# A change to a kernel

A Trainium2 kernel in raw Bass. Each change is traced through the code before it is run; then its result is given, and at the end why.

## The inputs

From the reference program:

~~~python
kernel_name = 'mk_conv_preact_d1_conv_nchw256_r4_664ca6'
_drawn_inputs = setup_inputs
def setup_inputs(seed: int=0):
    np.random.seed(seed)
    _w = jnp.asarray
    def _rec_inputs():
        import jax
        import jax.numpy as jnp
        _gk = jax.random.key(seed)
        x = -0.0003929 + 0.9999 * jax.random.normal(jax.random.fold_in(_gk, 1), (16, 64, 16, 16), jnp.float32)
        return x
    x = _rec_inputs()
    def _L0_conv_setup():
        import jax, jax.numpy as jnp
        import numpy as np
        HEADS = 8
        DIM_HEAD = 16
        DIM = 64
        HIDDEN = HEADS * DIM_HEAD
        EPS = 1e-05
        def group_norm(x, w, b, groups, eps=EPS):
            B, C, H, W = x.shape
            xg = x.reshape(B, groups, C // groups, H, W)
            mu = xg.mean(axis=(2, 3, 4), keepdims=True)
            var = xg.var(axis=(2, 3, 4), keepdims=True)
            xg = (xg - mu) * jax.lax.rsqrt(var + eps)
            x = xg.reshape(B, C, H, W)
            return x * w[None, :, None, None] + b[None, :, None, None]
        key = jax.random.key(seed)
        ks = jax.random.split(key, 4)
        B, H, W = (16, 16, 16)
        x = jax.random.normal(ks[0], (B, DIM, H, W), dtype=jnp.float32)
        qkv_w = jax.random.normal(ks[1], (3 * HIDDEN, DIM), dtype=jnp.float32) * 0.02
        qkv_b = jnp.zeros((3 * HIDDEN,), dtype=jnp.float32)
        out_w = jax.random.normal(ks[2], (DIM, HIDDEN), dtype=jnp.float32) * 0.02
        out_b = jnp.zeros((DIM,), dtype=jnp.float32)
        gn1_w = jnp.ones((DIM,), dtype=jnp.float32)
        gn1_b = jnp.zeros((DIM,), dtype=jnp.float32)
        gn2_w = jnp.ones((DIM,), dtype=jnp.float32)
        gn2_b = jnp.zeros((DIM,), dtype=jnp.float32)
        return {'x': x, 'gn1_w': gn1_w, 'gn1_b': gn1_b, 'qkv_w': qkv_w, 'qkv_b': qkv_b, 'out_w': out_w, 'out_b': out_b, 'gn2_w': gn2_w, 'gn2_b': gn2_b}
    _L0_conv_all = _L0_conv_setup()
    _L0_conv_in = {k: v for k, v in _L0_conv_all.items() if k in ('gn1_w', 'gn1_b', 'qkv_w', 'qkv_b', 'out_w', 'out_b', 'gn2_w', 'gn2_b')}
    del _L0_conv_all
    return {'x': x, 'L0_conv_gn1_w': _L0_conv_in['gn1_w'], 'L0_conv_gn1_b': _L0_conv_in['gn1_b'], 'L0_conv_qkv_w': _L0_conv_in['qkv_w'], 'L0_conv_qkv_b': _L0_conv_in['qkv_b'], 'L0_conv_out_w': _L0_conv_in['out_w'], 'L0_conv_out_b': _L0_conv_in['out_b'], 'L0_conv_gn2_w': _L0_conv_in['gn2_w'], 'L0_conv_gn2_b': _L0_conv_in['gn2_b']}
def setup_inputs(seed=0):
    import zlib
    import numpy as np
    out = dict(_drawn_inputs(seed))
    spreads = {'L0_conv_gn1_w': (1.0, 0.6),
     'L0_conv_gn1_b': (0.0, 0.507),
     'L0_conv_qkv_b': (0.0, 0.1),
     'L0_conv_out_b': (0.0, 0.1),
     'L0_conv_gn2_w': (1.0, 0.2),
     'L0_conv_gn2_b': (0.0, 0.1)}
    factors = {'L0_conv_qkv_w': 3.233}
    for name, (base, spread) in spreads.items():
        noise = np.random.default_rng([zlib.crc32(name.encode()), seed]).standard_normal(out[name].shape)
        drawn = base * np.exp(spread * noise) if base else spread * noise
        out[name] = jnp.asarray(drawn.astype(out[name].dtype))
    for name, factor in factors.items():
        out[name] = (out[name] * factor).astype(out[name].dtype)
    return out
~~~

## The kernel

This version passes the check below.

~~~python
import numpy as np
import concourse.bass as bass
import concourse.mybir as mybir
from contextlib import ExitStack
F32 = mybir.dt.float32
F32R = mybir.dt.float32r
ALU = mybir.AluOpType
ACT = mybir.ActivationFunctionType
AX = mybir.AxisListType
IMAGES, CHANNELS, SIDE = 16, 64, 16
PIX = SIDE * SIDE
HEADS, DIM = 8, 16
HIDDEN = HEADS * DIM
PAIRS = IMAGES // 2
P = 2 * CHANNELS
CHUNKS = PIX // 128
BLOCKS = 2 * CHUNKS
GROUPS = 32
GROUP_CH = CHANNELS // GROUPS
EPS = 1e-5
QSCALE = DIM ** -0.5
FIRST = 2
LOADS = ((0, 2), (2, 5), (5, 8))
DMA = 16
GN1_W, GN1_B, OUT_B, GN2_W, GN2_B, PARAMS = range(6)
CENTER, AVG_IMAGE, HEAD_MASK, MATRICES = range(4)
def attention_kernel(nc, x, params, weights, b_qkv, matrices, out):
    ctx = ExitStack()
    with ctx:
        def sb(name, shape, dt=F32):
            return ctx.enter_context(nc.sbuf_tensor(name, shape, dt))
        def sem(name):
            return ctx.enter_context(nc.semaphore(name))
        x_sb = sb("x_sb", [P, PAIRS, PIX])
        par_avg = sb("par_avg", [P, PARAMS + P])
        par, avg_group = par_avg[:, 0:PARAMS], par_avg[:, PARAMS:PARAMS + P]
        mats = sb("mats", [P, MATRICES, P])
        w_all = sb("w_all", [P, 3 * HIDDEN + CHANNELS])
        w_f, wo_sb = w_all[:, 0:3 * HIDDEN], w_all[:, 3 * HIDDEN:]
        w_hi = sb("w_hi", [P, 3 * HIDDEN], F32R)
        w_lo = sb("w_lo", [P, 3 * HIDDEN], F32R)
        brow = sb("brow", [64, 3 * HIDDEN])
        bsplit = sb("bsplit", [64, 3 * HIDDEN], F32R)
        ones = sb("ones", [64, 512], F32R)
        xstat = sb("xstat", [P, PAIRS, 6])
        xmv = sb("xmv", [P, PAIRS, 2])
        dev = sb("dev", [P, PAIRS])
        dev2 = sb("dev2", [P, PAIRS])
        gvar = sb("gvar", [P, PAIRS])
        pow_in = sb("pow_in", [P, PAIRS, 2])
        rstd = sb("rstd", [P, PAIRS, 2])
        minus_half = sb("minus_half", [P, 2 * PAIRS])
        coef_a = sb("coef_a", [P, PAIRS])
        mean_a = sb("mean_a", [P, PAIRS])
        coef_b = sb("coef_b", [P, PAIRS])
        coef_p = sb("coef_p", [P, PAIRS])
        mean_r = sb("mean_r", [P, PAIRS])
        rest0 = sb("rest0", [P, PAIRS])
        xn = sb("xn", [P, 2, PIX])
        split = sb("split", [P, 2, 2, PIX], F32R)
        xt = sb("xt", [P, 2, 2, PIX], F32R)
        kmx = sb("kmx", [128, BLOCKS * HEADS])
        ek = sb("ek", [128, 2, BLOCKS * HIDDEN])
        tree = sb("tree", [128, BLOCKS * HEADS, 8])
        tree2 = sb("tree2", [128, BLOCKS * HEADS, 4])
        tree3 = sb("tree3", [128, BLOCKS * HEADS, 2])
        ks = sb("ks", [128, 2, BLOCKS * HEADS])
        rks = sb("rks", [128, BLOCKS * HEADS])
        vs = sb("vs", [128, 2, BLOCKS * HIDDEN])
        nqmax = sb("nqmax", [HIDDEN, 2, 2])
        eq = sb("eq", [HIDDEN, 2, 2, PIX])
        qs = sb("qs", [HIDDEN, 2, 2])
        rq = sb("rq", [HIDDEN, 2, 2])
        ctxm = sb("ctxm", [HIDDEN, 2, HIDDEN])
        fold = sb("fold", [HIDDEN, 2, 2, CHANNELS])
        ostat = sb("ostat", [P, 6])
        omv = sb("omv", [P, 2, 2])
        cdev = sb("cdev", [P, 2])
        msq = sb("msq", [P, 2])
        ve = sb("ve", [P, 2])
        orstd = sb("orstd", [P, 2])
        obc = sb("obc", [P, 1])
        tm = sb("tm", [P, 2])
        coef_q = sb("coef_q", [P, 2])
        coef_r = sb("coef_r", [P, 2])
        tt = sb("tt", [P, 2, PIX])
        res = sb("res", [P, 2, PIX])
        def bank(name, shape):
            return ctx.enter_context(nc.psum_tensor(name, shape, F32))
        kv_ps = [bank(f"kv_ps{u}", [128, BLOCKS, 2, HEADS, DIM]) for u in range(2)]
        q_ps = bank("q_ps", [128, 2, PIX])
        c_ps = bank("c_ps", [128, 512])
        o_ps = [bank(f"o_ps{u}", [128, 512]) for u in range(2)]
        MEAN, VAR = PIX, PIX + 1
        ctx_ps = c_ps[:, 0:2 * HIDDEN]
        fold_ps = c_ps[:, 2 * HIDDEN:2 * HIDDEN + 2 * CHANNELS]
        x_in = [sem(f"x_in{n}") for n in range(len(LOADS))]
        par_in, mats_in, w_in, b_in = (sem(n) for n in ("par_in", "mats_in", "w_in", "b_in"))
        b_zero = sem("b_zero")
        ones_ready = sem("ones_ready")
        w_step = sem("w_step")
        w_ready = sem("w_ready")
        b_step = sem("b_step")
        b_ready = sem("b_ready")
        obc_done, obc_ready = sem("obc_done"), sem("obc_ready")
        xstat_ready, xmv_ready, gavg_done = sem("xstat_ready"), sem("xmv_ready"), sem("gavg_done")
        gn_step, pow_ready, rstd_ready = sem("gn_step"), sem("pow_ready"), sem("rstd_ready")
        coef_ready = sem("coef_ready")
        xn_ready, hi_ready, lo_ready = sem("xn_ready"), sem("hi_ready"), sem("lo_ready")
        xt_in = [sem(f"xt_in{u}") for u in range(2)]
        kv_done, q_done = sem("kv_done"), sem("q_done")
        kmax_ready, ksub_ready, kexp_ready = sem("kmax_ready"), sem("ksub_ready"), sem("kexp_ready")
        tree_step = sem("tree_step")
        ksum_ready, rks_ready, vs_ready = sem("ksum_ready"), sem("rks_ready"), sem("vs_ready")
        qmax_ready, qexp_ready, rq_ready = sem("qmax_ready"), sem("qexp_ready"), sem("rq_ready")
        ctx_done, ctxm_ready, fold_done, fold_ready = (
            sem("ctx_done"), sem("ctxm_ready"), sem("fold_done"), sem("fold_ready"))
        out_done, ostat_ready, omv_ready = sem("out_done"), sem("ostat_ready"), sem("omv_ready")
        cen_done, cdev_ready, msq_ready = sem("cen_done"), sem("cdev_ready"), sem("msq_ready")
        var_done, ve_ready, gn2_step, gn2_ready = (
            sem("var_done"), sem("ve_ready"), sem("gn2_step"), sem("gn2_ready"))
        tm_ready = sem("tm_ready")
        tt_ready, res_ready = sem("tt_ready"), sem("res_ready")
        stored = [sem(f"stored{u}") for u in range(2)]
        def at(j, u, lag):
            return 2 * j + u + lag, (u + lag) % 2, j + (u + lag) // 2
        def rows(image):
            return slice(image * CHANNELS, (image + 1) * CHANNELS)
        def there(p):
            return not isinstance(p, int) or 0 <= p < PAIRS
        def wait(eng, semaphore, value):
            if not isinstance(value, int) or value > 0:
                eng.wait_ge(semaphore, value)
        def run_pipeline(eng, step, first, steady, last):
            a, b = steady if LOOPS else (last + 1, last + 1)
            for i in range(first, a):
                step(i // 2, i % 2)
            if b > a:
                with eng.Fori(a // 2, b // 2) as j:
                    for i in (a, a + 1):
                        step(j + (i // 2 - a // 2), i % 2)
            for i in range(b, last + 1):
                step(i // 2, i % 2)
        def of(tensor, p):
            return tensor[:, bass.ds(p, 1)]
        block = ctx.enter_context(nc.Block())
        @block.sync
        def _(sp):
            x_pair = x.rearrange("(p b) c n -> p (b c) n", b=2)
            o_pair = out.rearrange("(p b) c n -> p (b c) n", b=2)
            for n, (a, b) in enumerate(LOADS):
                sp.dma_start(x_sb[:, a:b, :], x_pair[a:b].rearrange("p c n -> c p n")).then_inc(x_in[n], DMA)
            def stack(j, u):
                p, r, h = at(j, u, 2)
                if not there(p):
                    return
                wait(sp, hi_ready, p + 1)
                wait(sp, q_done, p - 1)
                for part in range(2):
                    if part:
                        wait(sp, lo_ready, p + 1)
                    for image in range(2):
                        sp.dma_start(xt[rows(part), r, image, :].bitcast(F32),
                                     split[rows(image), r, part, :].bitcast(F32)).then_inc(xt_in[r], DMA)
            def store(j, u):
                p, r, h = at(j, u, -3)
                if not there(p):
                    return
                wait(sp, res_ready, p + 1)
                sp.dma_start(o_pair[p], res[:, r, :]).then_inc(stored[r], DMA)
            def step(j, u):
                stack(j, u)
                store(j, u)
            run_pipeline(sp, step, -2, (4, 6), PAIRS + 2)
            for u in range(2):
                sp.wait_ge(stored[u], DMA * PAIRS // 2)
        @block.gpsimd
        def _(pool):
            nc.gpsimd.memset(brow[:], 0.0).then_inc(b_zero, 1)
            nc.gpsimd.memset(minus_half[:], -0.5)
            nc.gpsimd.memset(ones[:].bitcast(F32), 1.0).then_inc(ones_ready, 1)
            def group_rstd(g, a, b):
                pool.wait_ge(pow_ready, g + 1)
                nc.gpsimd.tensor_tensor(
                    rstd[:, a:b, :], pow_in[:, a:b, :],
                    minus_half[:, 2 * a:2 * b].rearrange("p (a t) -> p a t", t=2),
                    ALU.pow).then_inc(rstd_ready, 1)
            def low_part(j, u):
                p, r, h = at(j, u, 2)
                if not there(p):
                    return
                wait(pool, hi_ready, p + 1)
                nc.gpsimd.tensor_tensor(split[:, r, 1, :], xn[:, r, :], split[:, r, 0, :].bitcast(F32),
                                        ALU.subtract).then_inc(lo_ready, 1)
            def key_sums(j, u):
                p, r, h = at(j, u, 0)
                if not there(p):
                    return
                wait(pool, kexp_ready, p + 1)
                wait(pool, tree_step, 3 * p)
                e = ek[:, r, :].rearrange("p (g d) -> p g d", d=DIM)
                nc.gpsimd.tensor_tensor(tree[:], e[:, :, 0:8], e[:, :, 8:16], ALU.add).then_inc(tree_step, 1)
                pool.wait_ge(tree_step, 3 * p + 1)
                nc.gpsimd.tensor_tensor(tree2[:], tree[:, :, 0:4], tree[:, :, 4:8],
                                        ALU.add).then_inc(tree_step, 1)
                pool.wait_ge(tree_step, 3 * p + 2)
                wait(pool, ksum_ready, p)
                nc.gpsimd.tensor_tensor(tree3[:], tree2[:, :, 0:2], tree2[:, :, 2:4],
                                        ALU.add).then_inc(tree_step, 1)
                pool.wait_ge(tree_step, 3 * p + 3)
                wait(pool, rks_ready, p - 1)
                nc.gpsimd.tensor_tensor(ks[:, r, :], tree3[:, :, 0], tree3[:, :, 1],
                                        ALU.add).then_inc(ksum_ready, 1)
            def gn2_coefficients(j, u):
                p, r, h = at(j, u, -3)
                if not there(p):
                    return
                wait(pool, ve_ready, p + 1)
                wait(pool, tm_ready, p + 1)
                wait(pool, tt_ready, p - 1)
                nc.gpsimd.tensor_tensor(orstd[:, r:r + 1], ve[:, r:r + 1], minus_half[:, 0:1],
                                        ALU.pow).then_inc(gn2_step, 1)
                pool.wait_ge(gn2_step, 2 * p + 1)
                nc.gpsimd.tensor_tensor(coef_q[:, r:r + 1], orstd[:, r:r + 1], par[:, GN2_W:GN2_W + 1],
                                        ALU.mult).then_inc(gn2_step, 1)
                pool.wait_ge(gn2_step, 2 * p + 2)
                nc.gpsimd.tensor_scalar(coef_r[:, r:r + 1], tm[:, r:r + 1], coef_q[:, r:r + 1],
                                        of(rest0, p), ALU.mult, ALU.add).then_inc(gn2_ready, 1)
            def step(j, u):
                low_part(j, u)
                gn2_coefficients(j, u)
                key_sums(j, u)
            pool.wait_ge(par_in, DMA)
            pool.wait_ge(ones_ready, 1)
            group_rstd(0, 0, FIRST)
            pool.wait_ge(w_step, 2)
            nc.gpsimd.tensor_tensor(w_lo[:], w_f, w_hi[:].bitcast(F32), ALU.subtract).then_inc(w_ready, 1)
            low_part(-1, 0)
            low_part(-1, 1)
            group_rstd(1, FIRST, PAIRS)
            run_pipeline(pool, step, 0, (4, 6), PAIRS + 2)
        @block.scalar
        def _(act):
            act.dma_start(par_avg[:], params).then_inc(par_in, DMA)
            act.dma_start(w_all[:], weights).then_inc(w_in, DMA)
            act.wait_ge(b_zero, 1)
            act.dma_start(brow[0:33:32, :], b_qkv).then_inc(b_in, DMA)
            act.dma_start(mats[:], matrices).then_inc(mats_in, DMA)
            act.preload_act_table(ACT.Exp)
            def split_weights():
                act.wait_ge(w_step, 1)
                nc.scalar.activation(w_hi[:], w_f[:], ACT.Copy).then_inc(w_step, 1)
            def affine(j, u):
                p, r, h = at(j, u, 2)
                if not there(p):
                    return
                wait(act, coef_ready, 1 if isinstance(p, int) and p < FIRST else 2)
                wait(act, lo_ready, p - 1)
                nc.scalar.activation(xn[:, r, :], x_sb[:, p, :], ACT.Identity, bias=of(coef_b, p),
                                     scale=of(coef_a, p)).then_inc(xn_ready, 1)
            def high_part(j, u):
                p, r, h = at(j, u, 2)
                if not there(p):
                    return
                wait(act, xn_ready, p + 1)
                wait(act, xt_in[r], 4 * DMA * h)
                nc.scalar.activation(split[:, r, 0, :], xn[:, r, :], ACT.Copy).then_inc(hi_ready, 1)
            def key_exp(j, u):
                p, r, h = at(j, u, 0)
                if not there(p):
                    return
                wait(act, ksub_ready, p + 1)
                nc.scalar.activation(ek[:, r, :], ek[:, r, :], ACT.Exp).then_inc(kexp_ready, 1)
            def query_exp(j, u):
                p, r, h = at(j, u, 0)
                if not there(p):
                    return
                wait(act, qmax_ready, p + 1)
                wait(act, out_done, p - 1)
                wait(act, rq_ready, p - 1)
                for image in range(2):
                    last = nc.scalar.activation(eq[:, r, image, :], q_ps[:, image, :], ACT.Exp,
                                                bias=nqmax[:, r, image:image + 1],
                                                accum_out=qs[:, r, image:image + 1])
                last.then_inc(qexp_ready, 1)
            def fold_copy(j, u):
                p, r, h = at(j, u, -1)
                if not there(p):
                    return
                wait(act, fold_done, p + 1)
                wait(act, rq_ready, p + 1)
                wait(act, out_done, p - 1)
                for image in range(2):
                    last = nc.scalar.activation(fold[:, r, image, :],
                                                fold_ps[:, image * CHANNELS:(image + 1) * CHANNELS],
                                                ACT.Copy, scale=rq[:, r, image:image + 1])
                last.then_inc(fold_ready, 1)
            def normalise(j, u):
                p, r, h = at(j, u, -3)
                if not there(p):
                    return
                wait(act, gn2_ready, p + 1)
                wait(act, res_ready, p - 1)
                nc.scalar.activation(tt[:, r, :], o_ps[r][:, 0:PIX], ACT.Identity,
                                     bias=coef_r[:, r:r + 1], scale=coef_q[:, r:r + 1]).then_inc(tt_ready, 1)
            def step(j, u):
                affine(j, u)
                high_part(j, u)
                key_exp(j, u)
                normalise(j, u)
                query_exp(j, u)
                fold_copy(j, u)
            split_weights()
            affine(-1, 0)
            high_part(-1, 0)
            affine(-1, 1)
            high_part(-1, 1)
            key_exp(0, 0)
            query_exp(0, 0)
            affine(0, 0)
            high_part(0, 0)
            run_pipeline(act, step, 1, (4, 6), PAIRS + 2)
        @block.tensor
        def _(pe):
            def group_average(g, a, b):
                pe.wait_ge(xmv_ready, g + 1)
                nc.tensor.matmul(o_ps[g][:, 0:2 * (b - a)], avg_group,
                                 xmv[:, a:b, :], start=True, stop=True).then_inc(gavg_done, 1)
            def keys_values(j, u):
                p, r, h = at(j, u, 1)
                if not there(p):
                    return
                wait(pe, xt_in[r], 4 * DMA * (h + 1))
                wait(pe, vs_ready, p - 1)
                for image in range(2):
                    for chunk in range(CHUNKS):
                        nc.tensor.matmul(kv_ps[r][:, image * CHUNKS + chunk, :, :, :], ones[:, 0:128],
                                         bsplit[:, HIDDEN:3 * HIDDEN], start=(chunk == 0), stop=False,
                                         skip_group_check=True)
                    for chunk in range(CHUNKS):
                        pixels = xt[:, r, image, chunk * 128:(chunk + 1) * 128]
                        for w in (w_hi, w_lo):
                            ins = nc.tensor.matmul(kv_ps[r][:, image * CHUNKS + chunk, :, :, :], pixels,
                                                   w[:, HIDDEN:3 * HIDDEN], start=False,
                                                   stop=(chunk == CHUNKS - 1 and w is w_lo),
                                                   skip_group_check=True)
                ins.then_inc(kv_done, 1)
            def queries(j, u):
                p, r, h = at(j, u, 1)
                if not there(p):
                    return
                wait(pe, xt_in[r], 4 * DMA * (h + 1))
                wait(pe, qexp_ready, p)
                nc.tensor.matmul(q_ps[:, :, :], bsplit[:, 0:HIDDEN],
                                 ones[:].rearrange("p (i n) -> p i n", i=2), start=True, stop=False,
                                 skip_group_check=True)
                for w in (w_hi, w_lo):
                    ins = nc.tensor.matmul(q_ps[:, :, :], w[:, 0:HIDDEN], xt[:, r, :, :], start=False,
                                           stop=(w is w_lo), skip_group_check=True)
                ins.then_inc(q_done, 1)
            def context(j, u):
                p, r, h = at(j, u, -1)
                if not there(p):
                    return
                wait(pe, vs_ready, p + 1)
                wait(pe, fold_ready, p)
                for blk in range(BLOCKS):
                    image, chunk = divmod(blk, CHUNKS)
                    cols = slice(blk * HIDDEN, (blk + 1) * HIDDEN)
                    ins = nc.tensor.matmul(ctx_ps[:, image * HIDDEN:(image + 1) * HIDDEN],
                                           vs[:, r, cols], ek[:, r, cols],
                                           start=(blk == 0), stop=(chunk == CHUNKS - 1), skip_group_check=True)
                ins.then_inc(ctx_done, 1)
            def folds(j, u):
                p, r, h = at(j, u, -1)
                if not there(p):
                    return
                wait(pe, ctxm_ready, p + 1)
                for image in range(2):
                    ins = nc.tensor.matmul(fold_ps[:, image * CHANNELS:(image + 1) * CHANNELS],
                                           ctxm[:, image, :], wo_sb[:], start=False, stop=True,
                                           skip_group_check=True)
                ins.then_inc(fold_done, 1)
            def outputs(j, u):
                p, r, h = at(j, u, -2)
                if not there(p):
                    return
                wait(pe, fold_ready, p + 1)
                wait(pe, tt_ready, p - 1)
                for image in range(2):
                    ins = nc.tensor.matmul(o_ps[r][image * CHANNELS:(image + 1) * CHANNELS, 0:PIX],
                                           fold[:, r, image, :], eq[:, r, image, :], start=True, stop=True)
                ins.then_inc(out_done, 1)
            def centre(j, u):
                p, r, h = at(j, u, -2)
                if not there(p):
                    return
                wait(pe, omv_ready, p + 1)
                nc.tensor.matmul(o_ps[r][:, MEAN:MEAN + 1], mats[:, CENTER, :], omv[:, r, 0:1],
                                 start=True, stop=True).then_inc(cen_done, 1)
            def variance(j, u):
                p, r, h = at(j, u, -3)
                if not there(p):
                    return
                wait(pe, msq_ready, p + 1)
                nc.tensor.matmul(o_ps[r][:, VAR:VAR + 1], mats[:, AVG_IMAGE, :], msq[:, r:r + 1],
                                 start=True, stop=True).then_inc(var_done, 1)
            def step(j, u):
                outputs(j, u)
                variance(j, u)
                context(j, u)
                keys_values(j, u)
                folds(j, u)
                centre(j, u)
                queries(j, u)
            pe.wait_ge(par_in, DMA)
            group_average(0, 0, FIRST)
            group_average(1, FIRST, PAIRS)
            pe.wait_ge(mats_in, DMA)
            nc.tensor.matmul(c_ps[:, 0:1], mats[:, CENTER, :], par[:, OUT_B:OUT_B + 1],
                             start=True, stop=True).then_inc(obc_done, 1)
            pe.wait_ge(ones_ready, 1)
            pe.wait_ge(b_ready, 1)
            pe.wait_ge(w_ready, 1)
            keys_values(-1, 1)
            queries(-1, 1)
            keys_values(0, 0)
            queries(0, 0)
            pe.wait_ge(obc_ready, 1)
            run_pipeline(pe, step, 1, (3, 7), PAIRS + 2)
        @block.vector
        def _(dve):
            def channel_stats(g, a, b):
                for n, (first, last) in enumerate(LOADS):
                    for p in range(max(a, first), min(b, last)):
                        dve.wait_ge(x_in[n], DMA)
                        nc.vector.bn_stats(xstat[:, p, :], x_sb[:, p, :]).then_inc(xstat_ready, 1)
                for p in range(a, b):
                    dve.wait_ge(xstat_ready, p + 1)
                    ins = nc.vector.bn_aggr(xmv[:, p, :], xstat[:, p, :])
                ins.then_inc(xmv_ready, 1)
            def group_variance(g, a, b):
                n = b - a
                avg = o_ps[g][:, 0:2 * n].rearrange("p (a t) -> p a t", t=2)
                s = GN_STEPS * g
                dve.wait_ge(gavg_done, g + 1)
                nc.vector.tensor_tensor(dev[:, a:b], xmv[:, a:b, 0], avg[:, :, 0],
                                        ALU.subtract).then_inc(gn_step, 1)
                dve.wait_ge(gn_step, s + 1)
                nc.vector.tensor_tensor(dev2[:, a:b], dev[:, a:b], dev[:, a:b], ALU.mult).then_inc(gn_step, 1)
                dve.wait_ge(gn_step, s + 2)
                nc.vector.tensor_tensor(gvar[:, a:b], dev2[:, a:b], avg[:, :, 1], ALU.add).then_inc(gn_step, 1)
                dve.wait_ge(gn_step, s + 3)
                nc.vector.tensor_scalar(pow_in[:, a:b, 0], gvar[:, a:b], EPS, None, ALU.add)
                nc.vector.tensor_scalar(pow_in[:, a:b, 1], gvar[:, a:b], 1.0 + EPS, EPS * EPS,
                                        ALU.mult, ALU.add).then_inc(pow_ready, 1)
            def group_coefficients(g, a, b):
                n = b - a
                avg = o_ps[g][:, 0:2 * n].rearrange("p (a t) -> p a t", t=2)
                s = GN_STEPS * g
                dve.wait_ge(rstd_ready, g + 1)
                dve.wait_ge(par_in, DMA)
                nc.vector.tensor_scalar(coef_a[:, a:b], rstd[:, a:b, 1], par[:, GN1_W:GN1_W + 1], None,
                                        ALU.mult).then_inc(gn_step, 1)
                nc.vector.tensor_scalar(coef_p[:, a:b], rstd[:, a:b, 0], 1.0, None, ALU.add)
                nc.vector.tensor_tensor(mean_r[:, a:b], rstd[:, a:b, 0], avg[:, :, 0],
                                        ALU.mult).then_inc(gn_step, 1)
                dve.wait_ge(gn_step, s + 5)
                nc.vector.tensor_tensor(mean_a[:, a:b], coef_a[:, a:b], avg[:, :, 0],
                                        ALU.mult).then_inc(gn_step, 1)
                nc.vector.tensor_scalar(rest0[:, a:b], mean_r[:, a:b], -1.0, par[:, GN2_B:GN2_B + 1],
                                        ALU.mult, ALU.add)
                dve.wait_ge(gn_step, s + 6)
                nc.vector.tensor_scalar(coef_b[:, a:b], mean_a[:, a:b], -1.0, par[:, GN1_B:GN1_B + 1],
                                        ALU.mult, ALU.add).then_inc(coef_ready, 1)
            def prepare_weights():
                dve.wait_ge(w_in, DMA)
                nc.vector.tensor_scalar(w_f[:, 0:HIDDEN], w_f[:, 0:HIDDEN], QSCALE, None,
                                        ALU.mult).then_inc(w_step, 1)
            def prepare_bias():
                dve.wait_ge(b_in, DMA)
                nc.vector.tensor_scalar(brow[:, 0:HIDDEN], brow[:, 0:HIDDEN], QSCALE, None,
                                        ALU.mult).then_inc(b_step, 1)
                dve.wait_ge(b_step, 1)
                nc.vector.tensor_copy(bsplit[:], brow[:]).then_inc(b_step, 1)
                dve.wait_ge(b_step, 2)
                nc.vector.tensor_tensor(bsplit[32:33, :], brow[32:33, :], bsplit[32:33, :].bitcast(F32),
                                        ALU.subtract).then_inc(b_ready, 1)
            def keys_of(r):
                return kv_ps[r][:, :, 0, :, :]
            def values_of(r):
                return kv_ps[r][:, :, 1, :, :]
            def per_head(t):
                return t.rearrange("p (b g d) -> p b g d", b=BLOCKS, g=HEADS)
            def spread(t):
                return t.rearrange("p (b g) -> p b g", b=BLOCKS).unsqueeze(3).broadcast_to(
                    [128, BLOCKS, HEADS, DIM])
            def key_max(j, u):
                p, r, h = at(j, u, 0)
                if not there(p):
                    return
                wait(dve, kv_done, p + 1)
                wait(dve, ksub_ready, p)
                nc.vector.tensor_reduce(kmx[:], keys_of(r), AX.X, ALU.max).then_inc(kmax_ready, 1)
            def key_shift(j, u):
                p, r, h = at(j, u, 0)
                if not there(p):
                    return
                wait(dve, kmax_ready, p + 1)
                wait(dve, ctx_done, p - 1)
                nc.vector.tensor_tensor(per_head(ek[:, r, :]), keys_of(r), spread(kmx[:]),
                                        ALU.subtract).then_inc(ksub_ready, 1)
            def query_max(j, u):
                p, r, h = at(j, u, 0)
                if not there(p):
                    return
                wait(dve, q_done, p + 1)
                nc.vector.tensor_reduce(nqmax[:, r, :], q_ps[:, :, :], AX.X, ALU.max,
                                        negate=True).then_inc(qmax_ready, 1)
            def key_norm(j, u):
                p, r, h = at(j, u, -1)
                if not there(p):
                    return
                wait(dve, ksum_ready, p + 1)
                wait(dve, vs_ready, p)
                nc.vector.reciprocal(rks[:], ks[:, r, :]).then_inc(rks_ready, 1)
            def scale_values(j, u):
                p, r, h = at(j, u, -1)
                if not there(p):
                    return
                wait(dve, rks_ready, p + 1)
                wait(dve, ctx_done, p - 1)
                nc.vector.tensor_tensor(per_head(vs[:, r, :]), values_of(r), spread(rks[:]),
                                        ALU.mult).then_inc(vs_ready, 1)
            def mask_context(j, u):
                p, r, h = at(j, u, -1)
                if not there(p):
                    return
                wait(dve, qexp_ready, p + 1)
                wait(dve, fold_ready, p - 1)
                nc.vector.reciprocal(rq[:, r, :], qs[:, r, :]).then_inc(rq_ready, 1)
                wait(dve, ctx_done, p + 1)
                wait(dve, fold_done, p)
                nc.vector.tensor_tensor(ctxm[:], ctx_ps.rearrange("p (i d) -> p i d", i=2),
                                        mats[:, HEAD_MASK, :].unsqueeze(1).broadcast_to([P, 2, HIDDEN]),
                                        ALU.mult).then_inc(ctxm_ready, 1)
            def output_stats(j, u):
                p, r, h = at(j, u, -2)
                if not there(p):
                    return
                wait(dve, out_done, p + 1)
                wait(dve, omv_ready, p)
                nc.vector.bn_stats(ostat[:], o_ps[r][:, 0:PIX]).then_inc(ostat_ready, 1)
            def output_moments_waits(j, u):
                p, r, h = at(j, u, -2)
                if not there(p):
                    return
                wait(dve, ostat_ready, p + 1)
                wait(dve, tm_ready, p - 1)
            def output_moments(j, u):
                p, r, h = at(j, u, -2)
                if not there(p):
                    return
                nc.vector.bn_aggr(omv[:, r, :], ostat[:]).then_inc(omv_ready, 1)
            def deviation(j, u):
                p, r, h = at(j, u, -3)
                if not there(p):
                    return
                wait(dve, obc_ready, 1)
                wait(dve, cen_done, p + 1)
                nc.vector.tensor_tensor(cdev[:, r:r + 1], o_ps[r][:, MEAN:MEAN + 1], obc[:],
                                        ALU.add).then_inc(cdev_ready, 1)
            def squared_deviation(j, u):
                p, r, h = at(j, u, -3)
                if not there(p):
                    return
                wait(dve, cdev_ready, p + 1)
                nc.vector.scalar_tensor_tensor(out=msq[:, r:r + 1], in0=cdev[:, r:r + 1],
                                               scalar=cdev[:, r:r + 1], in1=omv[:, r, 1:2],
                                               op0=ALU.mult, op1=ALU.add).then_inc(msq_ready, 1)
                nc.vector.tensor_tensor(tm[:, r:r + 1], cdev[:, r:r + 1], omv[:, r, 0:1],
                                        ALU.subtract).then_inc(tm_ready, 1)
            def variance_eps(j, u):
                p, r, h = at(j, u, -3)
                if not there(p):
                    return
                wait(dve, var_done, p + 1)
                nc.vector.tensor_scalar(ve[:, r:r + 1], o_ps[r][:, VAR:VAR + 1], EPS, None, ALU.add).then_inc(ve_ready, 1)
            def finish(j, u):
                p, r, h = at(j, u, -3)
                if not there(p):
                    return
                wait(dve, tt_ready, p + 1)
                wait(dve, stored[r], DMA * h)
                nc.vector.scalar_tensor_tensor(out=res[:, r, :], in0=x_sb[:, p, :], scalar=of(coef_p, p),
                                               in1=tt[:, r, :], op0=ALU.mult,
                                               op1=ALU.add).then_inc(res_ready, 1)
            def step(j, u):
                key_max(j, u)
                deviation(j, u)
                key_norm(j, u)
                squared_deviation(j, u)
                scale_values(j, u)
                variance_eps(j, u)
                key_shift(j, u)
                query_max(j, u)
                mask_context(j, u)
                output_stats(j, u)
                output_moments_waits(j, u)
                finish(j, u)
                output_moments(j, u)
            channel_stats(0, 0, FIRST)
            group_variance(0, 0, FIRST)
            prepare_weights()
            prepare_bias()
            group_coefficients(0, 0, FIRST)
            channel_stats(1, FIRST, PAIRS)
            group_variance(1, FIRST, PAIRS)
            dve.wait_ge(obc_done, 1)
            nc.vector.tensor_copy(obc[:], c_ps[:, 0:1]).then_inc(obc_ready, 1)
            step(0, 0)
            group_coefficients(1, FIRST, PAIRS)
            run_pipeline(dve, step, 1, (4, 8), PAIRS + 2)
GN_STEPS = 6
LOOPS = True
def kernel(**inputs):
    import concourse.bacc as bacc
    from concourse.bass_utils import run_bass_kernel_spmd
    arr = {k: np.ascontiguousarray(v) for k, v in inputs.items()}
    names = ("gn1_w", "gn1_b", "out_b", "gn2_w", "gn2_b")
    params = np.stack([np.concatenate([arr["L0_conv_" + n]] * 2) for n in names], axis=1)
    c = np.arange(P)
    group = (c[:, None] // GROUP_CH == c[None, :] // GROUP_CH) / GROUP_CH
    image = (c[:, None] // CHANNELS == c[None, :] // CHANNELS) / CHANNELS
    heads = c[:, None] // DIM == c[None, :] // DIM
    matrices = np.stack([np.eye(P) - image, image, heads], axis=1).astype(np.float32)
    data = {
        "x": arr["x"].reshape(IMAGES, CHANNELS, PIX),
        "params": np.concatenate([params, group.astype(np.float32)], axis=1),
        "weights": np.concatenate([np.concatenate([arr["L0_conv_qkv_w"].T] * 2), arr["L0_conv_out_w"].T], axis=1),
        "b_qkv": np.stack([arr["L0_conv_qkv_b"]] * 2),
        "matrices": matrices,
    }
    nc = bacc.Bacc("TRN2", target_bir_lowering=False, num_devices=1)
    args = [nc.dram_tensor(n + "_dram", a.shape, mybir.dt.from_np(a.dtype), kind="ExternalInput").ap()
            for n, a in data.items()]
    out = nc.dram_tensor("out_dram", (IMAGES, CHANNELS, PIX), F32, kind="ExternalOutput").ap()
    attention_kernel(nc, *args, out)
    r = run_bass_kernel_spmd(nc, [{n + "_dram": a for n, a in data.items()}], core_ids=[0])
    return r.results[0]["out_dram"].reshape(IMAGES, CHANNELS, SIDE, SIDE)
~~~

## The check

Each version is built for the chip and then run in the instruction-level simulator with its race detector on. The run must end, and the outputs must be finite and agree with the reference within bounds. A version can fail by a data race, a semaphore race, a deadlock, NaN or inf, wrong values, a read of memory that it has not written, or a refusal by the build. The simulator fills memory that was never written with NaN and refuses most reads of bytes that still belong to an earlier tile.

## Change 1, to the kernel above

~~~diff
--- before.py
+++ after.py
@@ -19,8 +19,8 @@
 GROUP_CH = CHANNELS // GROUPS
 EPS = 1e-5
 QSCALE = DIM ** -0.5
-FIRST = 2
-LOADS = ((0, 2), (2, 5), (5, 8))
+NORMED = ((0, 1), (1, 3), (3, 8))
+LOADS = ((0, 1), (1, 3), (3, 8))
 DMA = 16
 GN1_W, GN1_B, OUT_B, GN2_W, GN2_B, PARAMS = range(6)
 CENTER, AVG_IMAGE, HEAD_MASK, MATRICES = range(4)
@@ -94,6 +94,7 @@
         MEAN, VAR = PIX, PIX + 1
         ctx_ps = c_ps[:, 0:2 * HIDDEN]
         fold_ps = c_ps[:, 2 * HIDDEN:2 * HIDDEN + 2 * CHANNELS]
+        gavg_banks = (o_ps[0], o_ps[1], c_ps)
         x_in = [sem(f"x_in{n}") for n in range(len(LOADS))]
         par_in, mats_in, w_in, b_in = (sem(n) for n in ("par_in", "mats_in", "w_in", "b_in"))
         b_zero = sem("b_zero")
@@ -128,6 +129,10 @@
             return slice(image * CHANNELS, (image + 1) * CHANNELS)
         def there(p):
             return not isinstance(p, int) or 0 <= p < PAIRS
+        def stacked(p):
+            return not isinstance(p, int) or 1 <= p < PAIRS
+        def stacks(r, h):
+            return h + r - 1
         def wait(eng, semaphore, value):
             if not isinstance(value, int) or value > 0:
                 eng.wait_ge(semaphore, value)
@@ -141,6 +146,8 @@
                         step(j + (i // 2 - a // 2), i % 2)
             for i in range(b, last + 1):
                 step(i // 2, i % 2)
+        def group_of(p):
+            return next(g for g, (a, b) in enumerate(NORMED) if p < b) if isinstance(p, int) else len(NORMED) - 1
         def of(tensor, p):
             return tensor[:, bass.ds(p, 1)]
         block = ctx.enter_context(nc.Block())
@@ -152,13 +159,13 @@
                 sp.dma_start(x_sb[:, a:b, :], x_pair[a:b].rearrange("p c n -> c p n")).then_inc(x_in[n], DMA)
             def stack(j, u):
                 p, r, h = at(j, u, 2)
-                if not there(p):
-                    return
-                wait(sp, hi_ready, p + 1)
+                if not stacked(p):
+                    return
+                wait(sp, hi_ready, p)
                 wait(sp, q_done, p - 1)
                 for part in range(2):
                     if part:
-                        wait(sp, lo_ready, p + 1)
+                        wait(sp, lo_ready, p)
                     for image in range(2):
                         sp.dma_start(xt[rows(part), r, image, :].bitcast(F32),
                                      split[rows(image), r, part, :].bitcast(F32)).then_inc(xt_in[r], DMA)
@@ -171,7 +178,7 @@
             def step(j, u):
                 stack(j, u)
                 store(j, u)
-            run_pipeline(sp, step, -2, (4, 6), PAIRS + 2)
+            run_pipeline(sp, step, -1, (4, 6), PAIRS + 2)
             for u in range(2):
                 sp.wait_ge(stored[u], DMA * PAIRS // 2)
         @block.gpsimd
@@ -179,7 +186,8 @@
             nc.gpsimd.memset(brow[:], 0.0).then_inc(b_zero, 1)
             nc.gpsimd.memset(minus_half[:], -0.5)
             nc.gpsimd.memset(ones[:].bitcast(F32), 1.0).then_inc(ones_ready, 1)
-            def group_rstd(g, a, b):
+            def group_rstd(g):
+                a, b = NORMED[g]
                 pool.wait_ge(pow_ready, g + 1)
                 nc.gpsimd.tensor_tensor(
                     rstd[:, a:b, :], pow_in[:, a:b, :],
@@ -187,9 +195,9 @@
                     ALU.pow).then_inc(rstd_ready, 1)
             def low_part(j, u):
                 p, r, h = at(j, u, 2)
-                if not there(p):
-                    return
-                wait(pool, hi_ready, p + 1)
+                if not stacked(p):
+                    return
+                wait(pool, hi_ready, p)
                 nc.gpsimd.tensor_tensor(split[:, r, 1, :], xn[:, r, :], split[:, r, 0, :].bitcast(F32),
                                         ALU.subtract).then_inc(lo_ready, 1)
             def key_sums(j, u):
@@ -232,12 +240,12 @@
                 key_sums(j, u)
             pool.wait_ge(par_in, DMA)
             pool.wait_ge(ones_ready, 1)
-            group_rstd(0, 0, FIRST)
+            group_rstd(0)
+            group_rstd(1)
             pool.wait_ge(w_step, 2)
             nc.gpsimd.tensor_tensor(w_lo[:], w_f, w_hi[:].bitcast(F32), ALU.subtract).then_inc(w_ready, 1)
-            low_part(-1, 0)
             low_part(-1, 1)
-            group_rstd(1, FIRST, PAIRS)
+            group_rstd(2)
             run_pipeline(pool, step, 0, (4, 6), PAIRS + 2)
         @block.scalar
         def _(act):
@@ -251,19 +259,21 @@
                 act.wait_ge(w_step, 1)
                 nc.scalar.activation(w_hi[:], w_f[:], ACT.Copy).then_inc(w_step, 1)
             def affine(j, u):
-                p, r, h = at(j, u, 2)
-                if not there(p):
-                    return
-                wait(act, coef_ready, 1 if isinstance(p, int) and p < FIRST else 2)
-                wait(act, lo_ready, p - 1)
+                p, r, h = at(j, u, 3)
+                if not there(p):
+                    return
+                wait(act, coef_ready, group_of(p) + 1)
+                wait(act, lo_ready, p - 2)
+                if isinstance(p, int) and p == 2:
+                    wait(act, q_done, 1)
                 nc.scalar.activation(xn[:, r, :], x_sb[:, p, :], ACT.Identity, bias=of(coef_b, p),
                                      scale=of(coef_a, p)).then_inc(xn_ready, 1)
             def high_part(j, u):
-                p, r, h = at(j, u, 2)
-                if not there(p):
+                p, r, h = at(j, u, 3)
+                if not stacked(p):
                     return
                 wait(act, xn_ready, p + 1)
-                wait(act, xt_in[r], 4 * DMA * h)
+                wait(act, xt_in[r], 4 * DMA * stacks(r, h))
                 nc.scalar.activation(split[:, r, 0, :], xn[:, r, :], ACT.Copy).then_inc(hi_ready, 1)
             def key_exp(j, u):
                 p, r, h = at(j, u, 0)
@@ -310,27 +320,33 @@
                 normalise(j, u)
                 query_exp(j, u)
                 fold_copy(j, u)
+            affine(-2, 1)
             split_weights()
             affine(-1, 0)
             high_part(-1, 0)
+            key_exp(0, 0)
+            query_exp(0, 0)
             affine(-1, 1)
             high_part(-1, 1)
-            key_exp(0, 0)
-            query_exp(0, 0)
             affine(0, 0)
             high_part(0, 0)
             run_pipeline(act, step, 1, (4, 6), PAIRS + 2)
         @block.tensor
         def _(pe):
-            def group_average(g, a, b):
+            def warm_up(count):
+                for n in range(count):
+                    nc.tensor.matmul(kv_ps[1][:, 0:2, :, :, :], ones[:, 0:128], ones[:], start=True,
+                                     stop=True)
+            def group_average(g):
+                a, b = NORMED[g]
                 pe.wait_ge(xmv_ready, g + 1)
-                nc.tensor.matmul(o_ps[g][:, 0:2 * (b - a)], avg_group,
+                nc.tensor.matmul(gavg_banks[g][:, 0:2 * (b - a)], avg_group,
                                  xmv[:, a:b, :], start=True, stop=True).then_inc(gavg_done, 1)
             def keys_values(j, u):
                 p, r, h = at(j, u, 1)
-                if not there(p):
-                    return
-                wait(pe, xt_in[r], 4 * DMA * (h + 1))
+                if not stacked(p):
+                    return
+                wait(pe, xt_in[r], 4 * DMA * (stacks(r, h) + 1))
                 wait(pe, vs_ready, p - 1)
                 for image in range(2):
                     for chunk in range(CHUNKS):
@@ -347,9 +363,9 @@
                 ins.then_inc(kv_done, 1)
             def queries(j, u):
                 p, r, h = at(j, u, 1)
-                if not there(p):
-                    return
-                wait(pe, xt_in[r], 4 * DMA * (h + 1))
+                if not stacked(p):
+                    return
+                wait(pe, xt_in[r], 4 * DMA * (stacks(r, h) + 1))
                 wait(pe, qexp_ready, p)
                 nc.tensor.matmul(q_ps[:, :, :], bsplit[:, 0:HIDDEN],
                                  ones[:].rearrange("p (i n) -> p i n", i=2), start=True, stop=False,
@@ -413,24 +429,49 @@
                 folds(j, u)
                 centre(j, u)
                 queries(j, u)
+            def first_products():
+                pe.wait_ge(xn_ready, 1)
+                pe.wait_ge(w_step, 1)
+                for image in range(2):
+                    for chunk in range(CHUNKS):
+                        nc.tensor.matmul(kv_ps[0][:, image * CHUNKS + chunk, :, :, :],
+                                         xn[rows(image), 0, chunk * 128:(chunk + 1) * 128],
+                                         w_f[rows(image), HIDDEN:3 * HIDDEN], start=(chunk == 0), stop=False,
+                                         skip_group_check=True)
+                pe.wait_ge(b_ready, 1)
+                for blk in range(BLOCKS):
+                    ins = nc.tensor.matmul(kv_ps[0][:, blk, :, :, :], ones[:, 0:128],
+                                           bsplit[:, HIDDEN:3 * HIDDEN], start=False,
+                                           stop=(blk % CHUNKS == CHUNKS - 1), skip_group_check=True)
+                ins.then_inc(kv_done, 1)
+                for image in range(2):
+                    nc.tensor.matmul(q_ps[:, image, :], w_f[rows(image), 0:HIDDEN], xn[rows(image), 0, :],
+                                     start=(image == 0), stop=False, skip_group_check=True)
+                nc.tensor.matmul(q_ps[:, :, :], bsplit[:, 0:HIDDEN],
+                                 ones[:].rearrange("p (i n) -> p i n", i=2), start=False, stop=True,
+                                 skip_group_check=True).then_inc(q_done, 1)
+            pe.wait_ge(ones_ready, 1)
+            warm_up(WARM[0])
             pe.wait_ge(par_in, DMA)
-            group_average(0, 0, FIRST)
-            group_average(1, FIRST, PAIRS)
+            group_average(0)
+            group_average(1)
+            warm_up(WARM[1])
+            first_products()
+            group_average(2)
             pe.wait_ge(mats_in, DMA)
-            nc.tensor.matmul(c_ps[:, 0:1], mats[:, CENTER, :], par[:, OUT_B:OUT_B + 1],
+            pe.wait_ge(coef_ready, 1)
+            nc.tensor.matmul(o_ps[0][:, 0:1], mats[:, CENTER, :], par[:, OUT_B:OUT_B + 1],
                              start=True, stop=True).then_inc(obc_done, 1)
-            pe.wait_ge(ones_ready, 1)
-            pe.wait_ge(b_ready, 1)
             pe.wait_ge(w_ready, 1)
-            keys_values(-1, 1)
-            queries(-1, 1)
             keys_values(0, 0)
             queries(0, 0)
+            pe.wait_ge(coef_ready, len(NORMED))
             pe.wait_ge(obc_ready, 1)
             run_pipeline(pe, step, 1, (3, 7), PAIRS + 2)
         @block.vector
         def _(dve):
-            def channel_stats(g, a, b):
+            def channel_stats(g):
+                a, b = NORMED[g]
                 for n, (first, last) in enumerate(LOADS):
                     for p in range(max(a, first), min(b, last)):
                         dve.wait_ge(x_in[n], DMA)
@@ -439,9 +480,9 @@
                     dve.wait_ge(xstat_ready, p + 1)
                     ins = nc.vector.bn_aggr(xmv[:, p, :], xstat[:, p, :])
                 ins.then_inc(xmv_ready, 1)
-            def group_variance(g, a, b):
-                n = b - a
-                avg = o_ps[g][:, 0:2 * n].rearrange("p (a t) -> p a t", t=2)
+            def group_variance(g):
+                a, b = NORMED[g]
+                avg = gavg_banks[g][:, 0:2 * (b - a)].rearrange("p (a t) -> p a t", t=2)
                 s = GN_STEPS * g
                 dve.wait_ge(gavg_done, g + 1)
                 nc.vector.tensor_tensor(dev[:, a:b], xmv[:, a:b, 0], avg[:, :, 0],
@@ -454,9 +495,9 @@
                 nc.vector.tensor_scalar(pow_in[:, a:b, 0], gvar[:, a:b], EPS, None, ALU.add)
                 nc.vector.tensor_scalar(pow_in[:, a:b, 1], gvar[:, a:b], 1.0 + EPS, EPS * EPS,
                                         ALU.mult, ALU.add).then_inc(pow_ready, 1)
-            def group_coefficients(g, a, b):
-                n = b - a
-                avg = o_ps[g][:, 0:2 * n].rearrange("p (a t) -> p a t", t=2)
+            def group_coefficients(g):
+                a, b = NORMED[g]
+                avg = gavg_banks[g][:, 0:2 * (b - a)].rearrange("p (a t) -> p a t", t=2)
                 s = GN_STEPS * g
                 dve.wait_ge(rstd_ready, g + 1)
                 dve.wait_ge(par_in, DMA)
@@ -609,20 +650,24 @@
                 output_moments_waits(j, u)
                 finish(j, u)
                 output_moments(j, u)
-            channel_stats(0, 0, FIRST)
-            group_variance(0, 0, FIRST)
+            channel_stats(0)
+            group_variance(0)
             prepare_weights()
+            channel_stats(1)
+            group_coefficients(0)
+            group_variance(1)
             prepare_bias()
-            group_coefficients(0, 0, FIRST)
-            channel_stats(1, FIRST, PAIRS)
-            group_variance(1, FIRST, PAIRS)
+            channel_stats(2)
+            group_coefficients(1)
+            group_variance(2)
+            step(0, 0)
             dve.wait_ge(obc_done, 1)
-            nc.vector.tensor_copy(obc[:], c_ps[:, 0:1]).then_inc(obc_ready, 1)
-            step(0, 0)
-            group_coefficients(1, FIRST, PAIRS)
+            nc.vector.tensor_copy(obc[:], o_ps[0][:, 0:1]).then_inc(obc_ready, 1)
+            group_coefficients(2)
             run_pipeline(dve, step, 1, (4, 8), PAIRS + 2)
 GN_STEPS = 6
 LOOPS = True
+WARM = (0, 0)
 def kernel(**inputs):
     import concourse.bacc as bacc
     from concourse.bass_utils import run_bass_kernel_spmd
~~~

### Trace

**1. The diff in order.**
- Constants: `FIRST` goes. `NORMED` and `LOADS` become (0,1), (1,3), (3,8).
- `gavg_banks = (o_ps[0], o_ps[1], c_ps)`.
- Helpers `stacked`, `stacks` and `group_of` are new.
- SP: `stack` skips pair 0 and waits for `hi_ready`/`lo_ready` at p. Its pipeline starts at -1.
- Pool: three `group_rstd` calls. `low_part` skips pair 0.
- ACT: `affine` and `high_part` go from lag 2 to lag 3. The prologue is reordered, and the `run_pipeline` line is unchanged.
- PE: `warm_up` (count 0), `first_products` for pair 0, three averages, and the output bias product moved to `o_ps[0]`.
- DVE: three groups interleaved, `step(0, 0)` earlier, and `obc` read from `o_ps[0]`.

**2. Are the `gn_step` values still right?** Each group adds 3 in `group_variance` and 3 in `group_coefficients`. The DVE order is gv0, gc0, gv1, gc1, gv2, gc2, so the bases are s = 0, 6, 12. Group 1 waits for 7, 8, 9, then 11 and 12. These match `s = GN_STEPS * g`.

**3. Does the prologue block?**
- gc0 needs `rstd_ready` 1 from Pool, which needs only `pow_ready` 1 and early semaphores.
- gv1 needs `gavg_done` 2. PE issues both averages before `first_products`.
- `first_products` needs `xn_ready` 1. `affine(-2, 1)` gives p = 0, r = 0, and waits for `coef_ready` 1 from gc0.
- It also needs `w_step` 1, already raised by `prepare_weights`, and `b_ready`, raised after gv1. Neither depends on the third average.
- gv2 needs `gavg_done` 3, issued after `first_products`; `xmv_ready` 3 comes from `channel_stats(2)`, ahead of gv2.
- ACT `affine(-1, 0)` gives p = 1 and needs `coef_ready` 2 from gc1. Pool then sees `hi_ready` 1, runs `low_part` and goes on to `group_rstd(2)`.
- ACT `key_exp(0, 0)` needs `ksub_ready` 1 from `step(0, 0)`, which needs `kv_done` 1 and `q_done` 1.
- gc2 needs `obc_done` and `rstd_ready` 3, neither held by an ACT instruction after `key_exp`.

The chain has no cycle.

**4. Are PSUM banks reused too soon?** The product into `o_ps[0][:, 0:1]` follows `pe.wait_ge(coef_ready, 1)`. gc0 raises that after its reads of average 0, since `mean_a` is waited for through `gn_step` 6. Average 2 in `c_ps` is read until `coef_ready` 3, and PE waits for `len(NORMED)` and `obc_ready` before its pipeline. Both reuses are covered.

**5. What does `first_products` accumulate?** `kv_ps[0]` has 4 × 256 fp32, two banks: image 0 fills the first and image 1 the second. Chunk 0 starts each bank and chunk 1 writes disjoint columns with clear bits, so it overwrites. The bias then adds. `q_ps` is one bank: image 0 starts it, image 1 writes columns 256..511 with clear bits, and the bias adds. `w_f[:, 0:HIDDEN]` is already scaled after `w_step` 1. Arithmetic is sound.

**6. Do its row tiles collide?** The two query products contract partitions 0..63 and 64..127 and write one bank back to back. The Trainium skill's PSUM page says that TensorE writes from different row tiles into one bank and quadrant can collide, and queue order alone does not separate them. No wait stands between the two, nor between the image 1 product and the bias product on rows 0..63. This is a real hardware risk. Whether the check models it is not shown.

**7. Are the stacked counts shifted consistently?**
- p = 1: r = 1, h = 0, `stacks` = 0. `keys_values` waits for 64, the four DMAs of SP step i = -1.
- p = 2: r = 0, h = 1, `stacks` = 0. `high_part` has no wait and `keys_values` waits for 64.
- p = 3: `stacks` = 1. `high_part` waits for `xt_in[1]` ≥ 64, `keys_values` for 128.
- `hi_ready` and `lo_ready` reach p after pair p. `affine` at p = 3 waits for `lo_ready` 1, the last reader of slot 1. At p = 2 `wait(act, q_done, 1)` covers PE's reads of `xn` slot 0.

All agree.

**8. Do the loop bounds fit the new lag?** PE keeps lag 1 with (3, 7): p = 4..7. SP and Pool keep lag 2 with (4, 6): p = 6, 7. ACT now uses lag 3 with `run_pipeline(act, step, 1, (4, 6), PAIRS + 2)`.
- Unrolled i = 1, 2, 3: p = 4, 5, 6.
- `Fori(2, 3)` has one trip, j = 2. With u = 0, `at(j, 0, 3)` gives p = 7, r = 1.
- With u = 1, `at(j, 1, 3)` gives p = 8, r = 0, h = 4.

Does a guard skip p = 8? `there` returns `not isinstance(p, int) or 0 <= p < PAIRS`. If p in the loop is an expression, it returns True; `stacked` does likewise. At lag 2 this iteration had p = 7, inside the tensor.

**9. What does p = 8 do?** `affine` reads `x_sb[:, 8, :]` from a tensor with pairs 0..7, and `of(coef_b, 8)` and `of(coef_a, 8)` from 8-column tensors. All three lie past their tensors. Does a wait stop it first? `lo_ready` ≥ 6 is met by pair 6 and `coef_ready` 3 is already up, so neither would stop it. `high_part` would then need `xn_ready` 9 and `xt_in[0]` ≥ 192. Pairs 2, 4 and 6 supply 192, so it would write `split` slot 0 and raise `hi_ready` to 8.

**10. Would the excess be harmless if unchecked?** Slot 0 of `xn` was last used by pair 6, whose `low_part` is complete, and no stack of pair 8 follows. Outputs could therefore stay right; the failure rests on the bounds of the access itself. Unrolled i ≥ 6 gives integers p ≥ 9, which are skipped.

**11. Weighing.** The out-of-range pair 8, if p is an expression there, comes on every schedule, in the ACT loop's only trip, and may be caught when the index is built or when it executes. The shared `q_ps` bank across row tiles comes earlier in time but depends on the checker modelling it. The likely failure is an access out of bounds; a pass would need that access not to be formed or to go unchecked.

Verdict before the run: it reads memory that it has not written, or goes out of bounds (chance of passing: 14 in 100).

### Result

The version failed with a data race.

~~~text
PsumBankConflict: PSUM bank conflict (core 0): PE WRITE(kv_ps0) and the earlier PE WRITE(kv_ps0) both use PSUM bank 1, partitions 0-31, and nothing orders them: the earlier instruction is PE instruction #6 and engine PE is only synchronized with PE instructions through #2. PSUM collision: two Tensor Engine matmuls from different row tiles (stationary operands at SBUF partitions 64 and 0, tiling mode 64x128) write the same PSUM bank quadrant (partitions 0-127 and 0-127) without ordering. The PE array runs different row tiles of one tiling mode concurrently; on trn2 this is NRT error 1004 (PSUM_COLLISION) at 4 or more fp32 columns per matmul and silently wrong sums at 1-2 columns.
Prior Instruction I-493 :  PE Matmult out=[dt.float32@kv_ps0_set+768:[[1024, 128], [1, 256]]] in=[dt.float32@w_all_set+28800:[[448, 64], [1, 256]], dt.float32@xn_set+32896:[[512, 64], [1, 128]]] start_tensor_calc=False stop_tensor_calc=False tile_size=(64, 128) tile_position=(64, 0) 
Current Instruction I-497 :  PE Matmult out=[dt.float32@kv_ps0_set+512:[[1024, 128], [1, 256]]] in=[dt.float32r@bsplit_set+128:[[384, 64], [1, 256]], dt.float32r@ones_set:[[512, 64], [1, 128]]] start_tensor_calc=False stop_tensor_calc=False tile_size=(64, 128) tile_position=(0, 0) 
~~~

## Trying a fix

Step 6 found this: I-493 is image 1, chunk 1 on rows 64..127, and I-497 the block 2 bias on rows 0..63, both in `kv_ps0` bank 1. Waits must separate row tiles there and in `q_ps`. For steps 8 and 9 the patch also unrolls ACT's single loop trip.

~~~diff
--- before.py
+++ after.py
@@ -101,4 +101,5 @@
         ones_ready = sem("ones_ready")
         w_step = sem("w_step")
+        row_step = sem("row_step")
         w_ready = sem("w_ready")
         b_step = sem("b_step")
@@ -331,5 +332,5 @@
             affine(0, 0)
             high_part(0, 0)
-            run_pipeline(act, step, 1, (4, 6), PAIRS + 2)
+            run_pipeline(act, step, 1, (4, 4), PAIRS + 2)
         @block.tensor
         def _(pe):
@@ -435,8 +436,10 @@
                 for image in range(2):
                     for chunk in range(CHUNKS):
-                        nc.tensor.matmul(kv_ps[0][:, image * CHUNKS + chunk, :, :, :],
+                        ins = nc.tensor.matmul(kv_ps[0][:, image * CHUNKS + chunk, :, :, :],
                                          xn[rows(image), 0, chunk * 128:(chunk + 1) * 128],
                                          w_f[rows(image), HIDDEN:3 * HIDDEN], start=(chunk == 0), stop=False,
                                          skip_group_check=True)
+                ins.then_inc(row_step, 1)
+                pe.wait_ge(row_step, 1)
                 pe.wait_ge(b_ready, 1)
                 for blk in range(BLOCKS):
@@ -447,5 +450,7 @@
                 for image in range(2):
                     nc.tensor.matmul(q_ps[:, image, :], w_f[rows(image), 0:HIDDEN], xn[rows(image), 0, :],
-                                     start=(image == 0), stop=False, skip_group_check=True)
+                                     start=(image == 0), stop=False,
+                                     skip_group_check=True).then_inc(row_step, 1)
+                    pe.wait_ge(row_step, image + 2)
                 nc.tensor.matmul(q_ps[:, :, :], bsplit[:, 0:HIDDEN],
                                  ones[:].rearrange("p (i n) -> p i n", i=2), start=False, stop=True,
~~~

`row_step` reaches 1 after the key and value products, then 2 and 3 after the two query products; PE waits for each count before the next row tile enters the bank. Each increment is issued ahead of its wait, so none can block. With `(4, 4)` every ACT pair is an integer and `there` drops pair 8. What remains is an ordering fault in the new prologue that the early stop hid. Chance of passing: 85 in 100.

The patched version passed the check.

The run confirms that the patched version passes; it was not run on a chip. "Step 6 found this" claims too much: step 6 names only pairs in `q_ps`, by the same rule. The patch orders the row tiles in both banks. "What remains is an ordering fault in the new prologue" was a risk and not a finding: the check reported no such fault once the early stop was gone. Waiting before bias block 0 is earlier than needed, since only blocks 2 and 3 share image 1's bank. Nothing in the results shows a need for the `(4, 4)` hunk.

## Why change 1 failed

The deciding rule stands in the message and the Trainium skill's PSUM page: TensorE writes from different row tiles of one tiling mode into one bank and quadrant need synchronization. `pe.wait_ge(b_ready, 1)` waits for DVE, which had not itself waited for either image 1 product, so it orders neither. Before the change every matmul's operands began at partition 0, so no second row tile existed. A chip could be harmed if the two writes overlap in time: they span 256 columns, and the page reports error 1004 at 4 or more.

The trace in hindsight. Step 6 had the mechanism but applied it only to `q_ps`. Step 5 had already placed image 1 and its bias in one `kv_ps[0]` bank, yet closed with "Arithmetic is sound" without comparing operand partitions 64 and 0. That pair is issued earlier and is the one reported.

Step 6 also left open "Whether the check models it", and step 11 ranked it second. The check runs a race detector and fails a version for a data race, and the PSUM page gives this case as measured, so the printed material favoured the bank conflict over the out-of-range access.

The arithmetic of steps 8 and 9 gives p = 8 in the ACT loop, but whether the guards let it through depends on p being an expression there. The verdict that rested on it was not what the run reported. Neither run shows an access for pair 8: the failing run reported the bank conflict, and in the patched version `there` drops that pair. Unrolling the trip is still sound: an access for pair 8 would lie past `x_sb`, `coef_a` and `coef_b`. Step 10's account, that extra values would reach no output, was not put to a test.

To carry over. When a change adds matmuls whose operands start at different SBUF partitions (0, 32, 64 or 96 for a row tile), list the row tile and PSUM bank × quadrant of each, bias products included, and, between different row tiles of one tiling mode in one bank × quadrant, require an explicit drain on TensorE or a wait that implies the earlier tile's product is complete: on that product, on a later matmul, or through another engine that waited for it.
